# A change to a kernel

A Trainium2 kernel in raw Bass. Each change is traced through the code before it is run; then its result is given, and at the end why.

## The kernel

This version passes the check below. Parts that the changes do not touch are left out, as marked.

~~~python
from contextlib import ExitStack
import concourse.bass as bass
from concourse import mybir
F32 = mybir.dt.float32
F32R = mybir.dt.float32r
F16 = mybir.dt.float16
I32 = mybir.dt.int32
U32 = mybir.dt.uint32
ALU = mybir.AluOpType
ACT = mybir.ActivationFunctionType
AX = mybir.AxisListType
P = 128
# ... lines 13 to 15 left out
class Counter:
    def __init__(self, sem):
        self.sem, self.value = sem, 0
    def mark(self, instruction, by=1):
        instruction.then_inc(self.sem, by)
        self.value += by
        return self, self.value
class Waits:
    def __init__(self):
        self.seen = {}
    def __call__(self, engine, *marks):
        for mark in marks:
            if mark is None:
                continue
            counter, value = mark
            key = (engine.engine, counter.sem.name)
            if self.seen.get(key, 0) < value:
                engine.wait_ge(counter.sem, value)
                self.seen[key] = value
def rsqrt_step(v, wait, done, y, t, x, ready, i):
    wait(v, ready)
# ... lines 37 to 53 left out
def rsqrt_steps(nc, wait, done, y, t, x, ready):
    for i in range(RSQRT_STEPS):
        ready = rsqrt_step(nc.vector, wait, done, y, t, x, ready, i)
    return ready
def build_program(nc, x, ctx, g_xattn, g_ffn, w_q, w_k, w_v, w_router, w_gate_up, w_down,
                  w_sh_gate_up, w_sh_down, out, stage="all"):
    B, N, D = x.shape
    M = ctx.shape[1]
    HD = 16
    H = D // HD
    KD = D // P
# ... lines 65 to 68 left out
    MT = [(r, min(P, M - r)) for r in range(0, M, P)]
    NMT = len(MT)
    VW = 2 * HD + 1
    SCALE = float(HD) ** -0.5
    MULT, ADD, SUB = ALU.mult, ALU.add, ALU.subtract
    stack = ExitStack()
    with stack:
        def sb(name, shape, dt, scope=None):
            return (scope or stack).enter_context(nc.sbuf_tensor(name, shape, dt))
        def counter(name):
            return Counter(stack.enter_context(nc.semaphore(name)))
        bank = [stack.enter_context(nc.psum_tensor(f"bank{i}", [P, 512], F32)) for i in range(8)]
        wait = Waits()
        pe, act, dve, pool = (counter(n) for n in ("pe_done", "act_done", "dve_done", "pool_done"))
        PE, ACTE, DVE, POOL, SP = nc.tensor, nc.scalar, nc.vector, nc.gpsimd, nc.sync
        ident32 = sb("ident32", [P, P], F32)
        ident16 = sb("ident16", [P, P], F16)
        gates = sb("gates", [P, 2], F32)
        x_all = sb("x_all", [N, B, D], F32)
# ... lines 88 to 100 left out
        XC = B // len(x_in)
# ... lines 102 to 108 left out
        def layer_norm_stats(b0, nb, ready):
            wait(DVE, ready)
# ... lines 111 to 119 left out
        bank_free = [None] * 8
# ... lines 121 to 127 left out
        if stage == "x1":
            st = counter("stores")
            wait(SP, *x1_done)
            s = st.mark(SP.dma_start(out.rearrange("b n d -> n b d"), x_all[:]), 16)
            wait(SP, s)
# ... lines 133 to 135 left out
        nc.all_engine_barrier()
        for _ in moe:
# ... lines 138 to 156 left out
def attention(env):
    (nc, stack, sb, counter, bank, wait, pe, act, dve, pool, PE, ACTE, DVE, POOL, SP, B, N, D, M, HD,
     H, KD, HPAIR, HROW, GH, NG, MT, NMT, VW, SCALE, MULT, ADD, SUB) = (env[k] for k in (
        "nc stack sb counter bank wait pe act dve pool PE ACTE DVE POOL SP B N D M HD H KD HPAIR "
# ... lines 161 to 163 left out
    x_all, ln_mv, ln_rstd, gates, gates_loaded, load_x, XC, x1_done, ctx = (
        env[k] for k in "x_all ln_mv ln_rstd gates gates_loaded load_x XC x1_done ctx".split())
    scope = ExitStack()
    with scope:
# ... lines 168 to 172 left out
        NRAW = 5
        raw = [carve(P, [D], F32) for i in range(NRAW)]
        raw_in = [counter(f"raw_in{i}") for i in range(NRAW)]
# ... lines 176 to 203 left out
        bank_free = env["bank_free"]
        n_raw = 0
        def load_rows(src):
# ... lines 207 to 209 left out
            wait(SP, raw_free[i])
            ready = raw_in[i].mark(SP.dma_start(raw[i][0:src.shape[0], :], src), 16)
# ... lines 212 to 237 left out
        def weight_on_pe(n):
            i, ready = w_loaded[n]
            bk = w_bank[n]
            wait(PE, ready, bank_free[bk])
# ... lines 242 to 254 left out
        for _ in range(NRAW):
# ... lines 256 to 262 left out
        SLOTS = len(units)
# ... lines 264 to 266 left out
        mark = {}
# ... lines 268 to 274 left out
        def transpose_source(slot, b, t):
            side = t % 2
            rows = MT[t][1] if t < NMT else N
            def on_pe():
                if t < NMT:
                    i, ready = ctx_loaded[b, t]
                    src = raw[i][0:rows, :]
                else:
                    src, ready = xn[:], mark["xn", b]
                bk = mark["bank", b, t] = next_tr_bank()
                wait(PE, ready, bank_free[bk])
# ... lines 286 to 297 left out
            def on_act():
                psum, hi, lo = views()
                wait(ACTE, mark["T", b, t], mark.get(("src free", side)))
# ... lines 301 to 309 left out
        def project(slots, b, t, weight):
            side = t % 2
            rows = MT[t][1] if t < NMT else N
# ... lines 313 to 315 left out
            def on_pe(n):
                k, a, c = products[n]
                if n == 0:
                    mark["bank", name] = bk = next_prj_bank()
                    wait(PE, mark["src", b, t], bank_free[bk])
# ... lines 321 to 326 left out
        def take_heads(slot, b, t, weight):
            rows, dst = (MT[t][1], k_raw[0:MT[t][1], t, :]) if t < NMT else (N, q_raw[:])
# ... lines 329 to 333 left out
            def take_square():
                wait(ACTE, mark.get("square free"))
# ... lines 336 to 345 left out
        def take_values(slot, b, t):
# ... lines 347 to 351 left out
            def on_act():
                wait(ACTE, mark[name], mark.get(("values", b - 3)))
# ... lines 354 to 360 left out
        def normalise_x(slot, b):
            def on_dve():
                wait(DVE, mark["stats", b // XC], mark.get("xn free"))
# ... lines 364 to 366 left out
        def rms_factors(slots, b):
# ... lines 368 to 372 left out
            def step(i):
                engine, done = (DVE, dve) if i == 0 else (POOL, pool)
                mark["rms", b] = rsqrt_step(engine, wait, done, rms[b % 2][:], rms_tmp[:], s,
# ... lines 376 to 379 left out
        def make_pack(slot, b, t):
            if t < NMT:
                rows, src, pack, places, low_place = MT[t][1], k_raw[:, t, :], k_pack[t], (0, 2 * HD), HD
            else:
                rows, src, pack, places, low_place = N, q_raw[:], q_pack, (0, HD), 2 * HD
            n = normed[t % 2][0:rows, :]
            nh = n.rearrange("p (h d) -> p h d", d=HD)
            def scale():
                wait(DVE, mark["rms", b], mark["raw", b, t], mark.get(("normed free", t % 2)))
# ... lines 389 to 406 left out
        def transpose_pack(slot, b, t, half):
            pack, rows = (k_pack[t], P) if t < NMT else (q_pack, N)
# ... lines 409 to 412 left out
            def on_pe():
                bk = mark[name] = next_tr_bank()
                wait(PE, mark["pack", b, t], bank_free[bk])
# ... lines 416 to 420 left out
            def on_act():
                wait(ACTE, mark["pack T", b, t, half], mark.get(("scored", b - 2)))
# ... lines 423 to 437 left out
        def scores(s):
            b, g, t = unit(s)
            bk = sc_banks[s % 2]
            wait(PE, mark["kT", b], bank_free[bk])
# ... lines 442 to 447 left out
        def exp_scores(s):
            bk = sc_banks[s % 2]
            i = s // 2 % NPR
            wait(ACTE, mark["scores", s % 2], mark.get(("probs free", i)))
# ... lines 452 to 454 left out
        def split_high(s):
            i = (s - 2) // 2 % NPR
            wait(DVE, mark["probs", i], mark.get(("split free", i)))
# ... lines 458 to 461 left out
            mark["split", i] = mark["probs free", i] = dve.mark(DVE.tensor_tensor(
                probs_lo[i][:, :, :, 0:N], probs[i][:], probs_hi[i][:, :, :, 0:N], SUB))
        def weighted_values(s):
# ... lines 465 to 468 left out
            wait(PE, mark["split", i], mark["v", b], bank_free[bk])
# ... lines 470 to 478 left out
        def take_outputs(b, g, heads_free):
            bk = pv_banks[g % 2]
            wait(ACTE, mark["values", b], heads_free())
# ... lines 482 to 484 left out
        def finish_attention(slot, b):
            o = heads_out[:, :, 0:HD]
            xb = x_all[:, b, :].rearrange("p (h d) -> p h d", d=HD)
            def invert():
                wait(DVE, mark["heads", b], mark["gates"])
# ... lines 490 to 507 left out
        pj_slots = [n * SLOTS // (PJ * len(projections)) for n in range(PJ * len(projections))]
        for j in range(KD):
            at(-2 * SLOTS + T_SLOTS[0] - KD + j, "pe", weight_on_pe, early + j)
            at(-2 * SLOTS + T_SLOTS[0] - KD + j + 1, "act", weight_on_act, early + j)
            at(-2 * SLOTS + T_SLOTS[0] - KD + j + 2, "dve", weight_on_dve, early + j)
# ... lines 513 to 516 left out
        def gate_factors():
            wait(ACTE, gates_loaded)
            mark["gates"] = act.mark(ACTE.activation(gates[:], gates[:], ACT.Tanh))
        at(-SLOTS, "act", gate_factors)
        for i in range(B // XC):
            at(-2 * SLOTS + 2 + 4 * i, "pe", request_x, i)
            at(-2 * SLOTS + 10 + 7 * i, "dve", x_stats, i)
        for b in range(-2, B):
            w0 = SLOTS * b
            c, d = b + 1, b + 2
            if d < B:
# ... lines 528 to 530 left out
                for i, (t, weight) in enumerate(projections):
# ... lines 532 to 538 left out
                rms_factors([w0 + SLOTS + s for s in RMS_SLOTS], d)
            if 0 <= c < B:
# ... lines 541 to 544 left out
            if b >= 0:
# ... lines 546 to 548 left out
                finish_attention(w0 + SLOTS + PV_LAG + 1, b)
        def x1_stats(b):
            wait(DVE, x1_done[b])
            m = dve.mark(DVE.bn_stats(env["ln_stats"][:, b, :], x_all[:, b, :]))
            wait(DVE, m)
            mark["x1 mv", b] = dve.mark(DVE.bn_aggr(ln_mv[:, b, :], env["ln_stats"][:, b, :]))
        def x1_var(c):
            ch = slice(XC * c, XC * c + XC)
            wait(DVE, *[mark["x1 mv", b] for b in range(XC * c, XC * c + XC)])
            mark["x1 rstd", c] = dve.mark(DVE.tensor_scalar(
                env["ln_var"][:, ch], ln_mv[:, ch, 1], LN_EPS, None, ADD))
        def x1_rstd(c, i):
            ch = slice(XC * c, XC * c + XC)
            engine, done = (DVE, dve) if i == 0 else (POOL, pool)
            mark["x1 rstd", c] = env["rstd_ready"][c] = rsqrt_step(
                engine, wait, done, ln_rstd[:, ch], env["ln_tmp"][:, ch], env["ln_var"][:, ch],
                mark["x1 rstd", c], i)
        moe, moe_at = env["moe"], env["moe_at"]
        for b in range(B):
            at(SLOTS * (b + 1) + X1_SLOT, "dve", x1_stats, b)
        for c in range(B // XC):
            s0 = SLOTS * XC * (c + 1) + X1_SLOT + 1
# ... lines 571 to 576 left out
        def free_arena():
            next(moe)
            moe.send((mark["prj", B - 1, NMT, "q"], mark["square free"], mark["scaled", B - 1, NMT]))
        s0 = SLOTS * (B - 2) + PACK_SLOTS[NMT] + 1
        at(s0, "pe", free_arena)
        for slot in range(s0 + 1, SLOTS * B):
# ... lines 583 to 586 left out
        for s in range(min(slot for slot, _ in agenda), max(slot for slot, _ in agenda) + 1):
# ... lines 588 to 602 left out
def feed_forward(env):
    (nc, stack, sb, counter, bank, PE, ACTE, DVE, POOL, SP, B, N, D, KD, MULT, ADD, SUB) = (
        env[k] for k in "nc stack sb counter bank PE ACTE DVE POOL SP B N D KD MULT ADD SUB".split())
    wait, pe, act, dve, pool, bank_free = (env[k] for k in "wait pe act dve pool bank_free".split())
    ident32, x_all, gates, out = (env[k] for k in "ident32 x_all gates out".split())
    ln_stats, ln_mv, ln_var, ln_rstd, ln_tmp = (
        env[k] for k in "ln_stats ln_mv ln_var ln_rstd ln_tmp".split())
    rstd_ready = env["rstd_ready"]
    w_router, w_gate_up, w_down, w_sh_gate_up, w_sh_down = (
        env[k] for k in "w_router w_gate_up w_down w_sh_gate_up w_sh_down".split())
    E, F = w_down.shape[0], w_down.shape[1]
    T = B * N
    CT = 4
    NCH = B // CT
    CW = CT * N
    FQ = 256
    NQ = F // FQ
    KF = FQ // P
    SLOTS = 2 * P
    MAX_SWEEPS = -(-T // SLOTS)
# ... lines 623 to 629 stand in the diff
        def buf(name, shape, dt):
            return sb(name, shape, dt, scope)
        carve_f32r, carve = carver(env["arena_f32r"]), carver(env["arena_f32"])
        NRAW = 4
        PART = KD * FQ
        raw = [carve(P, [PART], F32) for i in range(2)]
        w_split = [[[carve_f32r(P, [PART], F32R) for _ in range(2)] for _ in range(3)]]
        xnT = [[carve_f32r(P, [KD, CW], F32R) for _ in range(2)] for _ in range(2)]
        wrT = [carve_f32r(P, [KD, P], F32R) for _ in range(2)]
        rows = [carve(P, [D], F32) for i in range(4)]
        logitsT = carve(E, [CW], F32)
        logits = carve(N, [CT, E], F32)
        top = carve(N, [CT, E], F32)
        top_index = carve(N, [CT, E], U32)
        expert = carve(N, [CT], F32)
        gate = carve(N, [CT], F32)
        gate_rstd = carve(N, [CT], F32)
        onehot = carve(N, [CT, E], F16)
        counted = carve(N, [2, E], F16)
        chunk_count = carve(N, [E], F32)
        place = carve(N, [CT, E], F32)
        slot_f = carve(N, [CT], F32)
        slot = carve(N, [B], I32)
        token_id = carve(N, [B], I32)
        columns = carve(N, [E], F32)
        list_base = carve(N, [E], F32)
        before = carve(N, [N], F16)
        ones16 = carve(N, [N], F16)
        sweep_edges = carve(1, [MAX_SWEEPS], F32)
        sweeps_f = carve(1, [2], F32)
        sweeps = carve(1, [1], I32)
        none_fill = carve(P, [E * CAP // P], I32)
        list_ids = carve(P, [E, NT], I32)
        arena_free = yield
        for engine in (SP, ACTE, DVE, POOL):
            wait(engine, *arena_free)
        m = pool.mark(POOL.iota(token_id[:], [[N, B]], base=0, channel_multiplier=1))
        m = pool.mark(POOL.iota(columns[:], [[1, E]], base=0, channel_multiplier=0,
# ... lines 668 to 674 stand in the diff
        POOL.memset(ones16[:], 1.0)
        POOL.memset(counted[:], 0.0)
        for t in rows:
            m = pool.mark(POOL.memset(t[:], 0.0))
        wait(POOL, m)
        m = pool.mark(POOL.affine_select(out=before[:], in_=ones16[:], compare_op=ALU.is_gt, fill=0.0,
                                         base=0, pattern=[[1, N]], channel_multiplier=-1))
        constants_ready = m
        lists_io = counter("lists_io")
        wait(POOL, filled)
        lists_cleared = lists_io.mark(POOL.dma_start(
            lists.rearrange("(p c) o -> p (c o)", p=P), none_fill[:]), 16)
        yield
        NUNIT = 1
        def unit_parts(gate_up, down, q):
            g = gate_up.rearrange("(k p) f -> p k f", p=P)
            d = down.rearrange("(k p) n -> p k n", p=P)
            return [g[:, :, FQ * q:FQ * q + FQ], g[:, :, F + FQ * q:F + FQ * q + FQ],
                    d[:, KF * q:KF * q + KF, :]]
        class WeightStream:
            def __init__(self, parts, raw_in, wait, act, dve):
                self.parts, self.raw_in = parts, raw_in
                self.wait, self.act, self.dve = wait, act, dve
                self.loaded, self.n_split = [], 0
                self.raw_free = [None] * NRAW
                self.unit_free = [None] * 3
                self.ready = {}
                self.load(len(raw))
            def load(self, n):
                for part in self.parts[len(self.loaded):len(self.loaded) + n]:
                    i = len(self.loaded) % NRAW
                    self.wait(SP, self.raw_free[i])
                    dst = raw[i][:].rearrange("p (a c) -> p a c", a=part.shape[1])
                    self.loaded.append(self.raw_in[i].mark(SP.dma_start(dst, part), 16))
            def split(self, n, reload=True):
                for _ in range(min(n, len(self.parts) - self.n_split)):
                    part = self.n_split
                    self.n_split += 1
                    i = part % NRAW
                    u, which = divmod(part, 3)
                    hi, lo = w_split[u % NUNIT][which]
                    self.wait(ACTE, self.loaded[part], self.unit_free[u % NUNIT])
                    high = self.act.mark(ACTE.activation(hi[:], raw[i][:], ACT.Copy))
                    self.wait(DVE, high)
                    low = self.dve.mark(DVE.tensor_tensor(lo[:], raw[i][:], hi[:].bitcast(F32), SUB))
                    self.raw_free[i] = self.ready[part] = low
# ... lines 721 to 728 stand in the diff
            nonlocal n_bank
            n_bank += 1
            return ring[n_bank % len(ring)]
        def transpose_rows(src, n_rows, dst, ready, dst_free=None):
            bk = next_bank()
            wait(PE, ready, bank_free[bk])
            for k in range(KD):
                tr = PE.transpose(bank[bk][:, P * k:P * k + n_rows], src[:, P * k:P * k + P],
                                  ident32[0:n_rows, 0:n_rows])
            transposed = pe.mark(tr)
            psum = bank[bk][:].rearrange("p (k r) -> p k r", k=KD)[:, :, 0:n_rows]
            wait(ACTE, transposed, dst_free)
            high = act.mark(ACTE.activation(dst[0], psum, ACT.Copy))
            wait(DVE, high)
            low = dve.mark(DVE.tensor_tensor(dst[1], psum, dst[0].bitcast(F32), SUB))
            bank_free[bk] = low
            return low, transposed
        router_in = counter("router_in")
        wait(SP, constants_ready)
        router_loaded = router_in.mark(SP.dma_start(rows[0][0:E, :], w_router), 16)
        wait(DVE, constants_ready)
        for t in wrT:
            m = dve.mark(DVE.tensor_copy(t[:], rows[1][:].rearrange("p (k c) -> p k c", k=KD)))
        yield
        router_ready, transposed = transpose_rows(rows[0][0:E, :], E, [t[:, :, 0:E] for t in wrT],
                                                  router_loaded, m)
        rows_free = [transposed, None, None, None]
        n_rows = 0
        wait(PE, constants_ready)
        yield
        rows_out = [counter(f"rows_out{i}") for i in range(4)]
        table_io = counter("table_io")
        xnT_ready = [None] * NCH
        xs_done = [None] * NCH
        small_free = {}
# ... lines 764 to 767 left out
        def route(c):
            b0 = CT * c
            s = slice(b0, b0 + CT)
            r, bk = [None] * CT, [None] * CT
            normal, transposed, high = [None] * CT, [None] * CT, [None] * CT
            for step in range(CT + 3):
                j = step
                if j < CT:
                    r[j] = i = next_rows()
                    wait(DVE, rstd_ready[c], rows_free[i])
                    normal[j] = dve.mark(DVE.tensor_scalar(
                        rows[i][0:N, :], x_all[:, b0 + j, :], ln_mv[:, b0 + j, 0:1],
                        ln_rstd[:, b0 + j:b0 + j + 1], SUB, MULT))
                j = step - 3
                if 0 <= j < CT:
                    psum = bank[bk[j]][:].rearrange("p (k r) -> p k r", k=KD)[:, :, 0:N]
                    hi, lo = (t[:, :, N * j:N * j + N] for t in xnT[c])
                    wait(DVE, high[j])
                    xnT_ready[c] = bank_free[bk[j]] = dve.mark(
                        DVE.tensor_tensor(lo, psum, hi.bitcast(F32), SUB))
                j = step - 2
                if 0 <= j < CT:
                    psum = bank[bk[j]][:].rearrange("p (k r) -> p k r", k=KD)[:, :, 0:N]
                    wait(ACTE, transposed[j])
                    high[j] = act.mark(ACTE.activation(xnT[c][0][:, :, N * j:N * j + N], psum, ACT.Copy))
                j = step - 1
                if 0 <= j < CT:
                    bk[j] = next_bank()
                    wait(PE, normal[j], bank_free[bk[j]])
                    for k in range(KD):
                        tr = PE.transpose(bank[bk[j]][:, P * k:P * k + N],
                                          rows[r[j]][0:N, P * k:P * k + P], ident32[0:N, 0:N])
                    transposed[j] = rows_free[r[j]] = pe.mark(tr)
                yield
            bk = next_bank()
            wait(PE, xnT_ready[c], router_ready, bank_free[bk])
            for k in range(KD):
                for n, (a, x) in enumerate(((0, 0), (0, 1), (1, 0))):
                    mm = PE.matmul(bank[bk][:, 0:CW], wrT[a][:, k, :], xnT[c][x][:, k, :],
                                   start=(k == 0 and n == 0), stop=(k == KD - 1 and n == 2))
            m = pe.mark(mm)
            wait(ACTE, m, small_free.get("logitsT"))
            bank_free[bk] = m = act.mark(ACTE.activation(logitsT[:], bank[bk][0:E, 0:CW], ACT.Copy))
            yield
            bk = next_bank()
            wait(PE, m, bank_free[bk])
            for j in range(CT):
                tr = PE.transpose(bank[bk][0:N, E * j:E * j + E], logitsT[:, N * j:N * j + N],
                                  ident32[0:E, 0:E])
            m = small_free["logitsT"] = pe.mark(tr)
            yield
            wait(DVE, m, small_free.get("rank"))
            bank_free[bk] = m = dve.mark(DVE.tensor_copy(
                logits[:], bank[bk][0:N, 0:CT * E].rearrange("n (j e) -> n j e", j=CT)))
            wait(DVE, m)
            for j in range(CT):
# ... lines 824 to 826 left out
            yield
            wait(DVE, m)
            for j in range(CT):
                m = dve.mark(DVE.max_index(top_index[:, j, :], top[:, j, :], logits[:, j, :]))
            wait(DVE, tanh)
            g = dve.mark(DVE.tensor_scalar(gate[:], gate[:], 0.5, 0.5, MULT, ADD))
# ... lines 833 to 835 left out
            g = dve.mark(DVE.tensor_tensor(gate_rstd[:], gate[:], ln_rstd[:, s], MULT))
            wait(DVE, m)
            hot = dve.mark(DVE.tensor_tensor(
                onehot[:], columns[:].unsqueeze(1).to_broadcast([N, CT, E]),
                expert[:].unsqueeze(2).to_broadcast([N, CT, E]), ALU.is_equal))
            yield
            bk = next_bank()
            wait(PE, hot, bank_free[bk])
            done = counted[:, c % 2, :]
            for j in range(CT):
                o = bank[bk][0:N, E * j:E * j + E]
                terms = [(before, onehot[:, j, :])] + [(ones16, onehot[:, i, :]) for i in range(j)]
                terms.append((ones16, done))
                for n, (a, x) in enumerate(terms):
                    mm = PE.matmul(o, a[:], x, start=(n == 0), stop=(n == len(terms) - 1))
            ranked = pe.mark(mm)
            for j in range(CT):
                i = next_rows()
                wait(DVE, g, rows_free[i])
                m = xs_done[c] = dve.mark(DVE.tensor_scalar(
                    rows[i][0:N, :], x_all[:, b0 + j, :], ln_mv[:, b0 + j, 0:1],
                    gate_rstd[:, j:j + 1], SUB, MULT))
                wait(POOL, m)
                t0 = N * (b0 + j)
                rows_free[i] = rows_out[i].mark(
                    POOL.dma_start(gated_rows[t0:t0 + N, :], rows[i][0:N, :]), 16)
                if j % 2 == 1:
                    yield
            wait(DVE, hot, small_free.get("counts"))
            m = dve.mark(DVE.tensor_reduce(chunk_count[:], onehot[:].rearrange("n j e -> n e j"), AX.X, ADD))
            wait(DVE, ranked)
            bank_free[bk] = m2 = dve.mark(DVE.tensor_tensor(
                place[:], bank[bk][0:N, 0:CT * E].rearrange("n (j e) -> n j e", j=CT),
                list_base[:].unsqueeze(1).to_broadcast([N, CT, E]), ADD))
            wait(DVE, m)
            small_free["counts"] = dve.mark(
                DVE.tensor_tensor(counted[:, (c + 1) % 2, :], chunk_count[:], done, ADD))
            wait(DVE, m2)
            m = small_free["rank"] = dve.mark(DVE.tensor_tensor(place[:], place[:], onehot[:], MULT))
            yield
            wait(DVE, m)
            m = dve.mark(DVE.tensor_reduce(slot_f[:], place[:], AX.X, ADD))
            wait(DVE, m)
            m = dve.mark(DVE.tensor_copy(slot[:, s], slot_f[:]))
            wait(POOL, m, lists_cleared)
            for b in range(b0, b0 + CT):
                small_free["table"] = table_io.mark(POOL.indirect_dma_start(
                    lists, bass.IndirectOffsetOnAxis(ap=slot[:, b:b + 1], axis=0),
                    token_id[:, b:b + 1], None), 16)
            wait(PE, small_free["counts"])
# ... lines 886 to 892 stand in the diff
        NUNIT = 3
        raw += [buf(f"w_raw{i}", [P, PART], F32) for i in range(len(raw), NRAW)]
        xnT += [[buf(f"xnT_{p}{c}", [P, KD, CW], F32R) for p in ("hi", "lo")] for c in range(len(xnT), NCH)]
        w_split += [[[buf(f"w{n}{s}_{p}", [P, PART], F32R) for p in ("hi", "lo")] for n in ("gate", "up", "down")]
                    for s in range(1, NUNIT)]
        hT = [[buf("hT_hi0", [P, KF, CW], F32R), buf("hT_lo0", [P, KF, CW], F32R)],
              [buf("hT_hi1", [P, KF, CW], F32R), carve_f32r(P, [KF, CW], F32R)]]
        hidden = [carve(P, [CW], F32), buf("hidden1", [P, CW], F32)]
        y_rows = [buf(f"y_rows{i}", [P, D], F32) for i in range(NT)]
        def gate_up_product(n, wu, xs, width, w_ready, x_ready):
            hi, lo = (t[:, :, 0:width] for t in hT[n % 2])
            for j in range(KF):
                banks = []
                for which in range(2):
                    bk = next_bank()
                    banks.append(bk)
                    wait(PE, w_ready[which], x_ready, bank_free[bk])
                    w = [t[:].rearrange("p (k f) -> p k f", k=KD) for t in wu[which]]
                    for k in range(KD):
                        for i, (a, x) in enumerate(((0, 0), (0, 1), (1, 0))):
                            mm = PE.matmul(bank[bk][:, 0:width], w[a][:, k, P * j:P * j + P], xs[x][:, k, :],
                                           start=(k == 0 and i == 0), stop=(k == KD - 1 and i == 2))
                    m = pe.mark(mm)
                    between()
                    h = hidden[j % 2][:, 0:width]
                    if which == 0:
                        wait(ACTE, m, hidden_free[j % 2])
                        m = bank_free[bk] = act.mark(ACTE.activation(h, bank[bk][:, 0:width], ACT.Silu))
                        wait(DVE, m)
                    else:
                        wait(DVE, m)
                        m = bank_free[bk] = dve.mark(DVE.tensor_tensor(h, bank[bk][:, 0:width], h, MULT))
                wait(ACTE, m, hT_free[n % 2])
                high = act.mark(ACTE.activation(hi[:, j, :], h, ACT.Copy))
                wait(DVE, high)
                hidden_free[j % 2] = low = dve.mark(DVE.tensor_tensor(
                    lo[:, j, :], h, hi[:, j, :].bitcast(F32), SUB))
            return low
        hidden_free = [None] * 2
        hT_free = [None] * 2
        def down_product(n, wd, r0, n_r, bk, w_ready, h_ready, first, last):
            hi, lo = hT[n % 2]
            wait(PE, w_ready, h_ready, bank_free[bk])
            w = [t[:].rearrange("p (k n) -> p k n", k=KF) for t in wd]
            for j in range(KF):
                for i, (h, a) in enumerate(((hi, 0), (hi, 1), (lo, 0))):
                    mm = PE.matmul(bank[bk][0:n_r, :], h[:, j, r0:r0 + n_r], w[a][:, j, :],
# ... lines 940 to 957 stand in the diff
                x2_done[b] = bank_free[bk] = dve.mark(DVE.scalar_tensor_tensor(
                    out=x_all[:, b, :], in0=bank[bk][0:N, :], scalar=gates[0:N, 1:2],
# ... lines 960 to 1091 stand in the diff
def kernel(**inputs):
    import numpy as np
    import concourse.bacc as bacc
    from concourse.bass_utils import run_bass_kernel_spmd
    nc = bacc.Bacc("TRN2", target_bir_lowering=False, num_devices=1)
    arrays, args = {}, []
    for name in _INS:
        arrays[name] = np.ascontiguousarray(inputs[name])
        args.append(nc.dram_tensor(name, arrays[name].shape, mybir.dt.from_np(arrays[name].dtype),
                                   kind="ExternalInput").ap())
    out = nc.dram_tensor("out", arrays["x"].shape, F32, kind="ExternalOutput").ap()
    build_program(nc, *args, out)
    result = run_bass_kernel_spmd(nc, [arrays], core_ids=[0])
    return result.results[0]["out"]
~~~

## The check

Each version is built for the chip and then run in the instruction-level simulator with its race detector on. The run must end, and the outputs must be finite and agree with the reference within bounds. A version can fail by a data race, a semaphore race, a deadlock, NaN or inf, wrong values, a read of memory that it has not written, or a refusal by the build. The simulator fills memory that was never written with NaN and refuses most reads of bytes that still belong to an earlier tile. The race detector takes semaphore waits and drains, with what follows from them, as order. Queue order serves between TensorE's matmuls and transposes, except in the row-tile case below; on another engine it does not order a compute instruction's write after an earlier compute instruction's read, whatever the distance. It also counts as data races, when nothing orders them, two engines on one PSUM bank and 32-partition quadrant, reads included; two matmuls from different row tiles of one tiling mode into one bank and quadrant; and two Pool instructions in which different Q7 cores both read or both write the same 16 partitions, the cores being counted from each operand's start partition. A wait on an engine's compute instruction covers its earlier compute instructions. Most reads of SBUF or PSUM bytes last written under another tensor's name are refused, padding included.

## Change 1, to the kernel above

~~~diff
--- before.py
+++ after.py
@@ -623,7 +623,8 @@
     CAP = MAX_SWEEPS * SLOTS
     NT = SLOTS // P
     gated_rows = nc.dram_tensor("gated_rows", (T, D), F32).ap()
-    routed_rows = nc.dram_tensor("routed_rows", (T, D), F32).ap()
+    x2_rows = nc.dram_tensor("x2_rows", (T, D), F32).ap()
+    out_rows = out.rearrange("b n d -> (b n) d")
     lists = nc.dram_tensor("expert_lists", (E * CAP, 1), I32).ap()
     scope = ExitStack()
     with scope:
@@ -668,7 +669,7 @@
                                 allow_small_or_imprecise_dtypes=True))
         m = pool.mark(POOL.iota(list_base[:], [[CAP, E]], base=0, channel_multiplier=0,
                                 allow_small_or_imprecise_dtypes=True))
-        m = pool.mark(POOL.iota(sweep_edges[:], [[SLOTS, MAX_SWEEPS]], base=0, channel_multiplier=0,
+        m = pool.mark(POOL.iota(sweep_edges[:], [[SLOTS, MAX_SWEEPS]], base=SLOTS, channel_multiplier=0,
                                 allow_small_or_imprecise_dtypes=True))
         m = pool.mark(POOL.iota(none_fill[:], [[0, E * CAP // P]], base=T, channel_multiplier=0))
         filled = m
@@ -721,8 +722,9 @@
                     if reload:
                         self.load(1)
         raw_in = [counter(f"w_raw_in{i}") for i in range(NRAW)]
-        shared_w = WeightStream([p for q in range(NQ) for p in unit_parts(w_sh_gate_up, w_sh_down, q)],
-                                raw_in, wait, act, dve)
+        expert_parts = [p for e in range(E) for q in range(NQ) for p in unit_parts(w_gate_up[e], w_down[e], q)]
+        stream = WeightStream([p for q in range(NQ) for p in unit_parts(w_sh_gate_up, w_sh_down, q)]
+                              + expert_parts, raw_in, wait, act, dve)
         n_bank = 0
         ring = (2, 3)
         def next_bank():
@@ -886,7 +888,7 @@
             yield
         yield from route(0)
         for _ in range(len(raw)):
-            shared_w.split(1, reload=False)
+            stream.split(1, reload=False)
             yield
         yield "attention over"
         ring = (0, 1, 2, 3)
@@ -940,18 +942,19 @@
                                    start=(first and j == 0 and i == 0),
                                    stop=(last and j == KF - 1 and i == 2))
             return pe.mark(mm)
-        shared_w.load(NRAW)
+        stream.load(NRAW)
         routes = (step for c in range(1, NCH) for step in route(c))
         def beside_shared():
             next(routes, None)
             next(routes, None)
         between = beside_shared
         x2_done = [None] * B
+        x2_out = counter("x2_out")
         def shared_down(n, q, c, h_ready):
             for j in range(CT):
                 b = CT * c + j
                 bk = 4 + (CT * n + j) % 4
-                m = down_product(n, w_split[q % NUNIT][2], N * j, N, bk, shared_w.ready[3 * q + 2],
+                m = down_product(n, w_split[q % NUNIT][2], N * j, N, bk, stream.ready[3 * q + 2],
                                  h_ready, True, True)
                 between()
                 wait(DVE, m, xs_done[c], x2_done[b])
@@ -960,132 +963,152 @@
                     in1=x_all[:, b, :], op0=MULT, op1=ADD))
             hT_free[n % 2] = m
             if c == NCH - 1:
-                shared_w.unit_free[q % NUNIT] = m
-        pending = None
+                stream.unit_free[q % NUNIT] = m
+            if q == NQ - 1:
+                wait(ACTE, x2_done[CT * c + CT - 1])
+                small_free["x2"] = x2_out.mark(ACTE.dma_start(
+                    x2_rows[CW * c:CW * c + CW, :].rearrange("(b n) d -> n b d", n=N),
+                    x_all[:, CT * c:CT * c + CT, :]), 16)
+        class Sweep:
+            def __init__(self, index, stream, first_unit, sems, rows_free, xsT_free, ids_wait, x2_wait):
+                self.stream, self.u0, self.x2_wait = stream, first_unit, x2_wait
+                ids_io, *self.y_io = sems[:1 + 2 * NT]
+                self.rows_in = sems[1 + 2 * NT:]
+                self.rows_free, self.xsT_free, self.y_free = rows_free, xsT_free, [None] * NT
+                self.gathered, self.x_ready, self.residual = {}, {}, [None] * NT
+                by_sweep = lists.rearrange("(e s p i) o -> p e s (i o)", e=E, s=MAX_SWEEPS, i=NT)
+                wait(ACTE, ids_wait)
+                self.ids_ready = ids_io.mark(ACTE.dma_start(
+                    list_ids[:], by_sweep[:, :, index, :].rearrange("p e s i -> p (e s) i")), 16)
+            def gather(self, e):
+                wait(POOL, self.ids_ready)
+                for i in range(NT):
+                    r = (NT * e + i) % 4
+                    wait(POOL, self.rows_free[r])
+                    self.gathered[e, i] = self.rows_in[r].mark(POOL.indirect_dma_start(
+                        rows[r][:], None, gated_rows,
+                        bass.IndirectOffsetOnAxis(ap=list_ids[:, e, i:i + 1], axis=0),
+                        bounds_check=T - 1, oob_is_err=False), 16)
+            def transpose_expert(self, e):
+                for i in range(NT):
+                    r = (NT * e + i) % 4
+                    self.x_ready[e], self.rows_free[r] = transpose_rows(
+                        rows[r][:], P, [t[:, :, P * i:P * i + P] for t in xnT[e % 2]],
+                        self.gathered[e, i], self.xsT_free[e % 2])
+            def gather_residual(self, e):
+                wait(POOL, self.x2_wait)
+                for i in range(NT):
+                    wait(POOL, self.y_free[i])
+                    self.residual[i] = self.y_io[i].mark(POOL.indirect_dma_start(
+                        y_rows[i][:], None, x2_rows,
+                        bass.IndirectOffsetOnAxis(ap=list_ids[:, e, i:i + 1], axis=0),
+                        bounds_check=T - 1, oob_is_err=False), 16)
+            def down(self, n, e, q, h_ready):
+                u = self.u0 + n
+                for i in range(NT):
+                    bk = 4 + NT * (e % 2) + i
+                    m = down_product(n, w_split[u % NUNIT][2], P * i, P, bk, self.stream.ready[3 * u + 2],
+                                     h_ready, q == 0, q == NQ - 1)
+                    between()
+                    if q == NQ - 1:
+                        wait(DVE, m, self.residual[i])
+                        bank_free[bk] = added = dve.mark(DVE.scalar_tensor_tensor(
+                            out=y_rows[i][:], in0=bank[bk][:], scalar=gates[:, 1:2],
+                            in1=y_rows[i][:], op0=MULT, op1=ADD))
+                        wait(POOL, added)
+                        self.y_free[i] = self.y_io[NT + i].mark(POOL.indirect_dma_start(
+                            out_rows, bass.IndirectOffsetOnAxis(ap=list_ids[:, e, i:i + 1], axis=0),
+                            y_rows[i][:], None, bounds_check=T - 1, oob_is_err=False), 16)
+                hT_free[n % 2] = self.stream.unit_free[u % NUNIT] = m
+            def run(self, down_before):
+                for n, (e, q) in enumerate((e, q) for e in range(E) for q in range(NQ)):
+                    if q == 0 and e + 1 < E:
+                        self.gather(e + 1)
+                    if q == 1:
+                        self.gather_residual(e)
+                    if q == NQ - 1 and e + 1 < E:
+                        self.transpose_expert(e + 1)
+                    u = self.u0 + n
+                    h_ready = gate_up_product(
+                        n, w_split[u % NUNIT], [t[:, :, 0:SLOTS] for t in xnT[e % 2]], SLOTS,
+                        [self.stream.ready[3 * u], self.stream.ready[3 * u + 1]], self.x_ready[e])
+                    if q == NQ - 1:
+                        self.xsT_free[e % 2] = (pe, pe.value)
+                    if down_before:
+                        down_before()
+                    down_before = lambda n=n, e=e, q=q, h=h_ready: self.down(n, e, q, h)
+                down_before()
+        def splits(stream):
+            while True:
+                stream.split(1)
+                yield
+                yield
+        def sweep_semaphores(name):
+            return ([counter(f"{name}_{n}") for n in ["ids"] + [f"residual{i}" for i in range(NT)]
+                     + [f"y_out{i}" for i in range(NT)]] + [counter(f"{name}_rows{i}") for i in range(4)])
+        down_before = None
+        xnT_free = {}
         for n, (q, c) in enumerate((q, c) for q in range(NQ) for c in range(NCH)):
             h_ready = gate_up_product(n, w_split[q % NUNIT], [t[:] for t in xnT[c]], CW,
-                                      [shared_w.ready[3 * q], shared_w.ready[3 * q + 1]], xnT_ready[c])
-            if pending:
-                shared_down(*pending)
-            pending = (n, q, c, h_ready)
+                                      [stream.ready[3 * q], stream.ready[3 * q + 1]], xnT_ready[c])
+            xnT_free[c] = (pe, pe.value)
+            if down_before:
+                down_before()
+            down_before = lambda n=n, q=q, c=c, h=h_ready: shared_down(n, q, c, h)
             if c > 0 or q == 0:
-                shared_w.split(1)
-        shared_down(*pending)
+                stream.split(1)
+            if (q, c) == (NQ - 1, 1):
+                first = Sweep(slice(0, 1), stream, NQ, sweep_semaphores("first"), rows_free,
+                              [xnT_free[0], xnT_free[1]], small_free["table"], None)
+                first.gather(0)
+        first.transpose_expert(0)
         bk = next_bank()
         wait(PE, small_free["counts"], bank_free[bk])
         m = pe.mark(PE.matmul(bank[bk][0:N, 0:E], ones16[:], counted[:, NCH % 2, :], start=True, stop=True))
         wait(DVE, m)
-        m = dve.mark(DVE.tensor_reduce(sweeps_f[:, 0:1], bank[bk][0:1, 0:E], AX.X, ALU.max))
+        bank_free[bk] = m = dve.mark(DVE.tensor_reduce(sweeps_f[:, 0:1], bank[bk][0:1, 0:E], AX.X, ALU.max))
         wait(DVE, m)
         m = dve.mark(DVE.tensor_scalar(sweep_edges[:], sweep_edges[:], sweeps_f[:, 0:1], None, ALU.is_lt))
         wait(DVE, m)
         m = dve.mark(DVE.tensor_reduce(sweeps_f[:, 1:2], sweep_edges[:], AX.X, ADD))
         wait(DVE, m)
         sweeps_ready = dve.mark(DVE.tensor_copy(sweeps[:], sweeps_f[:, 1:2]))
+        between = splits(stream).__next__
+        def last_shared():
+            shared_last()
+            first.x2_wait = small_free["x2"]
+        shared_last = down_before
+        first.run(last_shared)
         for e in (PE, ACTE, DVE, POOL, SP):
             wait(e, sweeps_ready)
-        wait(POOL, small_free["table"], *rows_free, *x2_done)
-        wait(SP, small_free["table"])
-        n_sweeps = nc.values_load(sweeps[0:1, 0:1], min_val=1, max_val=MAX_SWEEPS)
-        loop_sems = ([counter(f"sweep_{n}") for n in "pe act dve ids y_rows0 y_rows1".split()]
-                     + [counter(f"sweep_rows{i}") for i in range(4)]
-                     + [counter(f"sweep_raw{i}") for i in range(NRAW)])
-        nc.all_engine_barrier()
-        with nc.Fori(0, n_sweeps) as sweep:
-            wait = Waits()
-            pe, act, dve, ids_io, *y_out = loop_sems[:6]
-            rows_in, raw_in = loop_sems[6:10], loop_sems[10:]
-            bank_free = [None] * 8
-            hidden_free, hT_free = [None] * 2, [None] * 2
-            y_free = [None] * NT
-            stream = WeightStream([p for e in range(E) for q in range(NQ)
-                                   for p in unit_parts(w_gate_up[e], w_down[e], q)],
-                                  raw_in, wait, act, dve)
-            by_sweep = lists.rearrange("(e s p i) o -> p e s (i o)", e=E, s=MAX_SWEEPS, i=NT)
-            ids_ready = ids_io.mark(ACTE.dma_start(
-                list_ids[:], by_sweep[:, :, bass.ds(sweep, 1), :].rearrange("p e s i -> p (e s) i")), 16)
-            gathered, xsT_free, x_ready = {}, [None] * 2, {}
-            rows_free = [None] * 4
-            def gather(e):
-                wait(POOL, ids_ready)
-                for i in range(NT):
-                    r = (NT * e + i) % 4
-                    wait(POOL, rows_free[r])
-                    gathered[e, i] = rows_in[r].mark(POOL.indirect_dma_start(
-                        rows[r][:], None, gated_rows,
-                        bass.IndirectOffsetOnAxis(ap=list_ids[:, e, i:i + 1], axis=0),
-                        bounds_check=T - 1, oob_is_err=False), 16)
-            def transpose_expert(e):
-                for i in range(NT):
-                    r = (NT * e + i) % 4
-                    x_ready[e], rows_free[r] = transpose_rows(
-                        rows[r][:], P, [t[:, :, P * i:P * i + P] for t in xnT[e % 2]], gathered[e, i],
-                        xsT_free[e % 2])
-            def expert_down(n, e, q, h_ready):
-                for i in range(NT):
-                    bk = 4 + NT * (e % 2) + i
-                    m = down_product(n, w_split[n % NUNIT][2], P * i, P, bk, stream.ready[3 * n + 2],
-                                     h_ready, q == 0, q == NQ - 1)
-                    between()
-                    if q == NQ - 1:
-                        wait(ACTE, m, y_free[i])
-                        bank_free[bk] = copied = act.mark(ACTE.activation(y_rows[i][:], bank[bk][:], ACT.Copy))
-                        wait(POOL, copied)
-                        y_free[i] = y_out[i].mark(POOL.indirect_dma_start(
-                            routed_rows, bass.IndirectOffsetOnAxis(ap=list_ids[:, e, i:i + 1], axis=0),
-                            y_rows[i][:], None, bounds_check=T - 1, oob_is_err=False), 16)
-                hT_free[n % 2] = stream.unit_free[n % NUNIT] = m
-            def splits():
-                while True:
-                    stream.split(1)
-                    yield
-                    yield
-            gather(0)
-            stream.split(3)
-            transpose_expert(0)
-            between = splits().__next__
-            pending = None
-            for n, (e, q) in enumerate((e, q) for e in range(E) for q in range(NQ)):
-                if q == 0 and e + 1 < E:
-                    gather(e + 1)
-                if q == NQ - 1 and e + 1 < E:
-                    transpose_expert(e + 1)
-                h_ready = gate_up_product(
-                    n, w_split[n % NUNIT], [t[:, :, 0:SLOTS] for t in xnT[e % 2]], SLOTS,
-                    [stream.ready[3 * n], stream.ready[3 * n + 1]], x_ready[e])
-                if q == NQ - 1:
-                    xsT_free[e % 2] = (pe, pe.value)
-                if pending:
-                    expert_down(*pending)
-                pending = (n, e, q, h_ready)
-            expert_down(*pending)
-            wait(POOL, *y_free, *[gathered[E - 2 + i // NT, i % NT] for i in range(2 * NT)])
-            wait(SP, *y_free)
+        wait(POOL, *first.y_free)
+        wait(SP, *first.y_free)
+        further = nc.values_load(sweeps[0:1, 0:1], min_val=0, max_val=MAX_SWEEPS - 1)
+        loop_sems = [counter(f"loop_{n}") for n in ("pe", "act", "dve")]
+        loop_sweep = sweep_semaphores("loop")
+        loop_raw = [counter(f"loop_raw{i}") for i in range(NRAW)]
+        with nc.If(further):
             nc.all_engine_barrier()
-            POOL.dma_reset()
-            for c in loop_sems:
-                POOL.sem_clear(c.sem)
-            nc.all_engine_barrier()
-        wait = Waits()
-        done = counter("final_done")
-        final_in = [counter(f"final_in{i}") for i in range(NRAW)]
-        stores = counter("stores")
-        PB = 2
-        free = [None] * NRAW
-        routed_b = routed_rows.rearrange("(b n) d -> n b d", n=N)
-        out_b = out.rearrange("b n d -> n b d")
-        for n in range(B // PB):
-            i, s = n % NRAW, slice(PB * n, PB * n + PB)
-            dst = raw[i][0:N, :].rearrange("n (b d) -> n b d", b=PB)
-            wait(SP, free[i])
-            loaded = final_in[i].mark(SP.dma_start(dst, routed_b[:, s, :]), 16)
-            wait(DVE, loaded)
-            free[i] = m = done.mark(DVE.scalar_tensor_tensor(
-                out=x_all[:, s, :], in0=dst, scalar=gates[0:N, 1:2], in1=x_all[:, s, :],
-                op0=MULT, op1=ADD))
-            wait(ACTE, m)
-            stored = stores.mark(ACTE.dma_start(out_b[:, s, :], x_all[:, s, :]), 16)
-        wait(ACTE, stored)
+            with nc.Fori(0, further) as sweep:
+                wait = Waits()
+                pe, act, dve = loop_sems
+                bank_free = [None] * 8
+                hidden_free, hT_free = [None] * 2, [None] * 2
+                loop_stream = WeightStream(expert_parts, loop_raw, wait, act, dve)
+                again = Sweep(bass.ds(sweep + 1, 1), loop_stream, 0, loop_sweep, [None] * 4,
+                              [None] * 2, None, None)
+                again.gather(0)
+                loop_stream.split(3)
+                again.transpose_expert(0)
+                between = splits(loop_stream).__next__
+                again.run(None)
+                wait(POOL, *again.y_free, *again.gathered.values())
+                wait(SP, *again.y_free)
+                nc.all_engine_barrier()
+                POOL.dma_reset()
+                for c in loop_sems + loop_sweep + loop_raw:
+                    POOL.sem_clear(c.sem)
+                nc.all_engine_barrier()
 _INS = ["x", "ctx_2048", "g_xattn", "g_ffn", "L0_xattn_Wq", "L0_xattn_Wk", "L0_xattn_Wv",
         "L0_ffn_router_w", "L0_ffn_w_gate_up", "L0_ffn_w_down", "L0_ffn_shared_gate_up",
         "L0_ffn_shared_down"]
~~~

### Trace

1. The diff, hunk by hunk.
 - DRAM: `routed_rows` goes; `x2_rows` (T, D) and the view `out_rows` come.
 - `sweep_edges` base moves from 0 to SLOTS.
 - One `stream` holds the shared parts followed by `expert_parts`, on the same `raw_in` semaphores.
 - `shared_w` is renamed to `stream` in the early splits and in the NRAW load.
 - `shared_down` stores x_all into `x2_rows` from ACT at q = NQ-1, on `x2_out`.
 - The expert sweep becomes class `Sweep`. Sweep 0 runs inline and later ones under `nc.If(further)`/`Fori`. `gather_residual` is new: x2_rows to `y_rows`. The ACT copy out of PSUM becomes a DVE `scalar_tensor_tensor` on y_rows, and the scatter goes to `out`. The final pass over x_all goes.

2. Sizes. Transposes fill `bank[bk]` viewed with k=KD in steps of P, and `down_product` writes a whole bank row, so D=512 fits. NT=2, KF=2. `t[:, :, 0:SLOTS]` on an xnT of width CW needs CW of at least 256, so N is at least 64. As a test case take N=64, NCH=4, T=1024; B and E are not printed.

3. Does the merged stream have each part split before use? Before the loop 2 parts are split (`for _ in range(len(raw))`). With NCH=4 there are 4 splits at q=0 and 3 per later q, giving 3NQ+3 in all. That is every shared part plus the whole first expert unit, so `ready[3*u]` for u=NQ exists. In `first.run`, trip n=0 calls `between` 4 times in gate/up and 4 times in `last_shared`, which gives 4 splits. Later trips have 4+2 calls and 3 splits. Unit n+1 needs 3(n+1) splits and has 3n+4. This closes.

4. Can a split overwrite a unit still being read? The fourth split of trip 0 is the gate part of expert unit 2. It goes to the slot of shared unit NQ-1, before `stream.unit_free[q % NUNIT] = m` is reached. After its own split, the only readers of that slot's gate part are the shared gate/up matmuls. ACT has already waited for later PE marks in expert unit 0's gate/up (`wait(ACTE, m, hidden_free[j % 2])`), and those cover the earlier matmuls. The down part of unit 2 comes on the second split of trip 1, after unit_free is set. This closes.

5. xnT[0] and xnT[1] are rewritten by expert 0 and expert 1. `xnT_free[c] = (pe, pe.value)` is taken after the last gate/up of chunks 0 and 1, because the Sweep is built at (NQ-1, 1). `transpose_rows` makes ACT wait for that value, and DVE waits for ACT. This closes.

6. hT parity. The last shared n is 4NQ-1, odd, and expert n=0 takes hT[0], whose `hT_free[0]` was set by shared n=4NQ-2. `last_shared` then runs after the first expert gate/up and reads hT[1]. Banks 4 to 7 go through `bank_free`. No overlap.

7. x2_rows. The ACT DMA waits `x2_done[CT * c + CT - 1]`, the last DVE add of the chunk, which covers the earlier three. Four stores share `x2_out`, but only the full total of 64 is waited for, so partial counts cannot mislead. `first.x2_wait` is set inside `down_before()` of trip 0, and `gather_residual(0)` comes at trip 1. This closes.

8. gated_rows. The old code had `wait(POOL, small_free["table"], *rows_free, *x2_done)` before any gather. Now `gather(0)` waits `ids_ready` and then `self.rows_free[0]` only, before reading arbitrary rows of gated_rows. The last writes on rows_out1, 2 and 3 may be outstanding by those semaphores. `ids_ready` follows the full `table_io` total, whose DMAs were issued later on the POOL queue. The Trainium skill, DMA page, says every one of the 16 engines posts for a SWDGE DMA, with a strongly ordered write that lands after that engine's earlier writes. On the chip, that total therefore implies the earlier rows_out writes. The same page warns that DMAs through one queue are not ordered in general, and whether the race detector credits this implication is not shown. A possible data race stays open here, less than certain.

9. Sweep count. `sweep_edges` becomes 256, 512, ...; the number below the largest count is the number of further sweeps, 0 for counts up to 256. `Fori` uses index `sweep + 1`, at most MAX_SWEEPS-1. In bounds. All loop semaphores are cleared after the POOL and SP waits and a barrier.

10. gates. The operand widens from `gates[0:N, 1:2]` to `gates[:, 1:2]`. `ACTE.activation(gates[:], gates[:], ACT.Tanh)` writes all 128 rows. Legal and written. The new DVE instruction has one PSUM tensor input and one SBUF tensor input, which is allowed.

11. Who writes `y_rows` before the DVE add reads it? The tensors are made by `y_rows = [buf(f"y_rows{i}", [P, D], F32) for i in range(NT)]`. Formerly `ACTE.activation(y_rows[i][:], bank[bk][:], ACT.Copy)` wrote all 128 partitions. Now the only writer before the add is the indirect gather from x2_rows with `bounds_check=T - 1, oob_is_err=False`. The add then reads `in1=y_rows[i][:]`, every partition.

12. Are there out-of-bounds ids? `none_fill` is an iota with base T and step 0, and fills every list slot. `lists_cleared` puts it into DRAM, and the scatter overwrites only slots in use. Slot order is "(e s p i)", so an expert with c tokens uses slots 0 to c-1 of 256 in sweep 0. With c=128, partitions 64 to 127 of both list_ids columns hold T. Id T exceeds T-1 and the gather skips those rows. At T=1024, full lists need 256 tokens for every expert, possible only with four or fewer experts evenly loaded, while the index step `max_index` works on groups of eight. Padding is practically certain for expert 0 or a nearby one.

13. Does anything else initialise those partitions? The sibling tensors have it: `for t in rows: m = pool.mark(POOL.memset(t[:], 0.0))`. That loop covers `rows` only, and y_rows is created later, after the yield "attention over". The printed lines between its creation and the first `gather_residual` hold no memset or other write of y_rows. The omitted lines 764 to 767 precede its creation. So for a padded slot, `scalar_tensor_tensor` reads bytes never written under the name y_rows. They are either fresh NaN or bytes left by an attention tensor in released space.

14. Does it matter that the result is discarded? The scatter to out_rows skips the same ids, so out itself would be right: each token has one expert, and each gets x2 plus gate times expert output. The values are harmless, but the check counts the read itself.

15. Weighing. The unwritten read in y_rows occurs for the first expert with fewer than 256 tokens, at its q=NQ-1 down product, on every schedule. The race of step 8 comes earlier in time but depends on whether the later SWDGE total is taken as order. A NaN on the way would be the same defect seen otherwise. The forecast is a refused read of unwritten memory or of another tensor's bytes in y_rows.

Verdict before the run: it reads memory that it has not written, or goes out of bounds (chance of passing: 17 in 100).

### Result

The version produced NaN or inf.

~~~text
NonfiniteError: y_rows0 has 10240 nan elements, 15.625%
~~~

## Trying a fix

Steps 11 to 13 found it. The message's 10240 NaN elements at 15.625% make 65536, 128 rows of 512, so 20 unfilled partitions of `y_rows0`: a list of 215 or 216 tokens. Both `y_rows` tiles need initial values before the first residual gather.

~~~diff
--- before.py
+++ after.py
@@ -902,4 +902,7 @@
         hidden = [carve(P, [CW], F32), buf("hidden1", [P, CW], F32)]
         y_rows = [buf(f"y_rows{i}", [P, D], F32) for i in range(NT)]
+        for t in y_rows:
+            y_cleared = pool.mark(POOL.memset(t[:], 0.0))
+        wait(POOL, y_cleared)
         def gate_up_product(n, wu, xs, width, w_ready, x_ready):
             hi, lo = (t[:, :, 0:width] for t in hT[n % 2])
~~~

Every partition of both tiles is written under its own name, and Pool's wait orders the zeros before the gathers and so before the DVE adds. Padded rows stay finite and are never scattered; later sweeps inherit finite rows. No space is added, and the barrier before `for _ in moe` likely protects reused attention bytes. The main remaining risk is the `gated_rows` ordering of step 8, should the detector report it only later. Chance of passing: 80 in 100.

The patched version passed the check.

By the code, the memsets initialise every partition of both `y_rows` tiles before the first add, and the run met no fault; the patched version was not run on a chip. The memsets cure the fault and keep the whole change. `wait(POOL, y_cleared)` stands at creation, so Pool waits there, earlier than the first residual gather needs. That the barrier protects reused attention bytes was a guess resting partly on left-out lines.

## Why change 1 failed

The deciding rule is the check's own: memory never written holds NaN, and a full-tile read of it counts even if the result is discarded. Before the change, `ACTE.activation(y_rows[i][:], bank[bk][:], ACT.Copy)` wrote every partition first.

By the code a chip's output would not be harmed: the add works row by row, and the scatter skips the same ids. The memsets remove the unwritten read and change no row of `out`.

The trace in hindsight. The forecast was right about the unwritten read, and steps 11 to 13 decided it. Step 15's "a refused read" took the form of NaN in `y_rows0`, which it had allowed for. Step 13's "for a padded slot" and step 15's "for the first expert with fewer than 256 tokens" are too wide. A row that one expert has filled stays written, so an expert 0 with 256 or more tokens would have filled both `y_rows` tiles, and a later padded expert would read no unwritten row. The NaN in `y_rows0` shows that expert 0's list was short here.

Step 8's "`self.rows_free[0]` only" holds for the first of the two DMAs in `gather(0)`. With NT = 2 the second also waits for `rows_free[1]`, so for that one only rows_out2 and rows_out3 are left to `ids_ready`. The patched version leaves these waits as they were and meets no race in the simulator, which settles nothing for a chip.

Steps 3, 4, 6, 7 and 12 use the NCH = 4 or T = 1024 that step 2 assumed; step 5 needs neither. Step 12's `max_index` remark about groups of eight was a guess toward the expert count.

To carry over. When a full-tile write is replaced by an indirect gather that skips out-of-range ids, check that the skipped rows have been initialised before a full-tile instruction reads them, even if a later scatter discards the result.
